# A change to a kernel

A Trainium2 kernel in raw Bass. Each change is traced through the code before it is run; then its result is given, and at the end why.

## The inputs

From the reference program:

~~~python
kernel_name = 'mk_adj_seq_d1_adj_512_18ca49'
_drawn_inputs = setup_inputs
def setup_inputs(seed: int = 0):
    np.random.seed(seed)
    _w = jnp.asarray
    def _rec_inputs():
        import jax
        import jax.numpy as jnp
        _gk = jax.random.key(seed)
        x = -0.0005207 + 1.001 * jax.random.normal(jax.random.fold_in(_gk, 1), (8192, 512), jnp.float32)
        _a = jax.random.bernoulli(jax.random.fold_in(_gk, 2), 0.00195312, (8192, 8192))
        adj = _a.astype(jnp.int32)
        return x, adj
    x, adj = _rec_inputs()
    def _L0_gnn_setup():
        import jax, jax.numpy as jnp
        import numpy as np
        N, DIM = (4096, 512)
        F_OUT = DIM // 8
        HID = int(DIM * 2.0)
        ALPHA = 0.2
        MASK_VAL = -9000000000000000.0
        def _layernorm(x, g, b, eps=1e-05):
            mu = x.mean(-1, keepdims=True)
            var = ((x - mu) ** 2).mean(-1, keepdims=True)
            return (x - mu) * jax.lax.rsqrt(var + eps) * g + b
        key = jax.random.key(seed)
        ks = jax.random.split(key, 8)
        x = jax.random.normal(ks[0], (N, DIM), jnp.float32)
        adj = jax.random.randint(ks[1], (N, N), 0, 2, jnp.int32)
        W = jax.random.normal(ks[2], (DIM, F_OUT), jnp.float32) * 0.1
        a = jax.random.normal(ks[3], (2 * F_OUT, 1), jnp.float32) * 0.1
        fc_w = jax.random.normal(ks[4], (DIM, F_OUT), jnp.float32) * 0.1
        fc_b = jnp.zeros((DIM,), jnp.float32)
        ln1_g = jnp.ones((DIM,), jnp.float32)
        ln1_b = jnp.zeros((DIM,), jnp.float32)
        ln2_g = jnp.ones((DIM,), jnp.float32)
        ln2_b = jnp.zeros((DIM,), jnp.float32)
        fc1_w = jax.random.normal(ks[5], (HID, DIM), jnp.float32) * 0.05
        fc1_b = jnp.zeros((HID,), jnp.float32)
        fc2_w = jax.random.normal(ks[6], (DIM, HID), jnp.float32) * 0.05
        fc2_b = jnp.zeros((DIM,), jnp.float32)
        return dict(x=x, adj=adj, W=W, a=a, fc_w=fc_w, fc_b=fc_b, ln1_g=ln1_g, ln1_b=ln1_b, ln2_g=ln2_g, ln2_b=ln2_b, fc1_w=fc1_w, fc1_b=fc1_b, fc2_w=fc2_w, fc2_b=fc2_b)
    _L0_gnn_all = _L0_gnn_setup()
    _L0_gnn_in = {k: v for k, v in _L0_gnn_all.items() if k in ('W', 'a', 'fc_w', 'fc_b', 'ln1_g', 'ln1_b', 'ln2_g', 'ln2_b', 'fc1_w', 'fc1_b', 'fc2_w', 'fc2_b', )}
    del _L0_gnn_all
    return {
        "x": x,
        "adj": adj,
        "L0_gnn_W": _L0_gnn_in["W"],
        "L0_gnn_a": _L0_gnn_in["a"],
        "L0_gnn_fc_w": _L0_gnn_in["fc_w"],
        "L0_gnn_fc_b": _L0_gnn_in["fc_b"],
        "L0_gnn_ln1_g": _L0_gnn_in["ln1_g"],
        "L0_gnn_ln1_b": _L0_gnn_in["ln1_b"],
        "L0_gnn_ln2_g": _L0_gnn_in["ln2_g"],
        "L0_gnn_ln2_b": _L0_gnn_in["ln2_b"],
        "L0_gnn_fc1_w": _L0_gnn_in["fc1_w"],
        "L0_gnn_fc1_b": _L0_gnn_in["fc1_b"],
        "L0_gnn_fc2_w": _L0_gnn_in["fc2_w"],
        "L0_gnn_fc2_b": _L0_gnn_in["fc2_b"],
    }
def setup_inputs(seed=0):
    import zlib
    import numpy as np
    out = dict(_drawn_inputs(seed))
    spreads = {'L0_gnn_fc_b': (0.0, 0.1),
     'L0_gnn_ln1_g': (1.0, 0.2),
     'L0_gnn_ln1_b': (0.0, 0.1),
     'L0_gnn_ln2_g': (1.0, 0.2),
     'L0_gnn_ln2_b': (0.0, 0.1),
     'L0_gnn_fc1_b': (0.0, 0.1),
     'L0_gnn_fc2_b': (0.0, 0.1)}
    factors = {}
    for name, (base, spread) in spreads.items():
        noise = np.random.default_rng([zlib.crc32(name.encode()), seed]).standard_normal(out[name].shape)
        drawn = base * np.exp(spread * noise) if base else spread * noise
        out[name] = jnp.asarray(drawn.astype(out[name].dtype))
    for name, factor in factors.items():
        out[name] = (out[name] * factor).astype(out[name].dtype)
    return out
~~~

## The kernel

This version passes the check below. Parts that the changes do not touch are left out, as marked.

~~~python
from contextlib import ExitStack
import concourse.bass as bass
from concourse import mybir
F32 = mybir.dt.float32
F32R = mybir.dt.float32r
BF16 = mybir.dt.bfloat16
I32 = mybir.dt.int32
I8 = mybir.dt.int8
U8 = mybir.dt.uint8
U32 = mybir.dt.uint32
FP8 = mybir.dt.float8e4
ALU = mybir.AluOpType
ACT = mybir.ActivationFunctionType
AX_X = mybir.AxisListType.X
RMAX = bass.bass_isa.ReduceOp.max
P = 128
Q = 32
SLOPE = 0.2
# ... lines 19 to 21 left out
EDGE_WORD = 0x40404040
class Steps:
    def __init__(self, eng, sem, before):
        self.eng, self.sem, self.n = eng, sem, before
    def did(self, ins):
        ins.then_inc(self.sem, 1)
        self.n = self.n + 1
    def wait(self):
        self.eng.wait_ge(self.sem, self.n)
def in_register(eng, value):
    return value if isinstance(value, int) else eng.snap(value)
def gat_layer(nc, x, adj, W, a, fc_wT, fc_b, ln1_g, ln1_b, ln2_g, ln2_b, fc1_wT, fc1_b, fc2_wT, fc2_b, out):
    N, D = x.shape
    F = W.shape[1]
    HID = fc1_wT.shape[1]
    KC = D // P
    HC = HID // P
    C1 = F + 1
    PART = 3 * C1
    NB = N // 512
    SUB = 4
    NBL = 16
    STG = 4
    QC = N // 4
    NT = N // P
# ... lines 47 to 52 stand in the diff
    s_dram = nc.dram_tensor("f_src_rows", [1, N], F32).ap()
    with ExitStack() as ctx:
        def sb(name, shape, dt):
            return ctx.enter_context(nc.sbuf_tensor(name, shape, dt))
        def sem(name):
            return ctx.enter_context(nc.semaphore(name))
        uv = sb("uv", [P, NT, 2 * PART], BF16)
        w1h = sb("w1h", [P, KC, HID], F32R)
        w1l = sb("w1l", [P, KC, HID], F32R)
        w2h = sb("w2h", [P, HC, D], F32R)
        w2l = sb("w2l", [P, HC, D], F32R)
        fch = sb("fch", [P, D], F32R)
        fcl = sb("fcl", [P, D], F32R)
        adj_ring = sb("adj_ring", [P, RING, 2048], I32)
        byte_ring = sb("byte_ring", [P, BYTES, 2048], U8)
        edges = sb("edges", [P, 2, 2048], U32)
        signs = sb("signs", [P, CR, 512], U32)
        xrows = sb("xrows", [P, SUB, D], F32)
# ... lines 71 to 76 left out
        srows = sb("srows", [P, 2, 512], F32)
        hcat = sb("hcat", [P, SUB, P], F32R)
        hT = sb("hT", [P, SUB * P], F32R)
        biases = sb("biases", [3, 2, D], BF16)
        ones3 = sb("ones3", [3, P], BF16)
        ident = sb("ident", [P, P], F32)
# ... lines 83 to 88 stand in the diff
        c1 = sb("c1", [P, HC], F32)
        b1c = sb("b1c", [P, HC], F32)
        lnc = sb("lnc", [P, 4, KC], F32)
# ... lines 92 to 101 stand in the diff
        rowp = ctx.enter_context(nc.psum_tensor("rowp", [P, 2, 512], F32))
        turn = ctx.enter_context(nc.psum_tensor("turn", [P, 2, 512], F32))
        whs = edges[:, :, :].bitcast(F32).rearrange("p a b -> p (a b)").rearrange("p (t f) -> p t f", f=F)
        xin = [
            adj_ring[:, 0, :].bitcast(F32), adj_ring[:, 1, :].bitcast(F32),
            xrows[:, :, :].rearrange("p a b -> p (a b)"), work[:, 0:2048],
        ]
        xT = signs[:, :, :].bitcast(F32)
        wx = m_f[:, :, :].rearrange("p a b -> p (a b)")[:, 0:KC * 66].rearrange("p (c f) -> p c f", c=KC)
        wraw = srows[:, 0, 0:KC * F].rearrange("p (c f) -> p c f", c=KC)
        wprod = srows[:, 0, 256:512].rearrange("p (c f) -> p c f", c=KC)
        a_bc = srows[:, 1, 0:2 * F]
        crow = srows[:, 1, 128:194]
        b1rep = xT[:, 3, :].rearrange("p (c m) -> p c m", c=KC)
# ... lines 116 to 123 stand in the diff
        num = work[:, 1544:1804].rearrange("p (s c) -> p s c", s=SUB)
        hp = work[:, 1804:2060].rearrange("p (s c) -> p s c", s=SUB)
# ... lines 126 to 134 stand in the diff
        xin_landed = [sem(f"xin_landed{i}") for i in range(4)]
        stats_step = sem("stats_step")
# ... lines 137 to 144 stand in the diff
        wh_ready = sem("wh_ready")
        table_step = sem("table_step")
        s_stored = sem("s_stored")
        s_landed = sem("s_landed")
        dmax_ready = sem("dmax_ready")
        s_turned = sem("s_turned")
        wsum_done = sem("wsum_done")
        exps_done = sem("exps_done")
        uv_rest = sem("uv_rest")
        uv_part = sem("uv_part")
        srow_landed = sem("srow_landed")
        bias_step = sem("bias_step")
        bias_landed = sem("bias_landed")
# ... lines 158 to 163 stand in the diff
        evac_step = sem("evac_step")
        h_turned = sem("h_turned")
        hT_ready = sem("hT_ready")
# ... lines 167 to 175 left out
        m_ready = sem("m_ready")
        fc2_done = sem("fc2_done")
        out_added = sem("out_added")
# ... lines 179 to 210 stand in the diff
                    sp.wait_ge(x_turned, used)
                    load_xin(4 * i + u, u)
            sp.wait_ge(wh_ready, NBL)
# ... lines 214 to 217 left out
            sp.dma_start(snat, s_dram.rearrange("a (t p) -> (a t) p", p=P)).then_inc(s_landed, 16)
            def load_srows(n):
                sp.dma_start(srows[:, n % 2, :], s_dram[0:1, bass.ds(n * 512, 512)].to_broadcast([P, 512]))\
                  .then_inc(srow_landed, 16)
# ... lines 222 to 232 left out
            def load_w(j):
                src = fc1_wT[P * (j // 2):P * (j // 2) + P, 512 * (j % 2):512 * (j % 2) + 512] if j < 8 \
                    else fc2_wT[P * (j - 8):P * (j - 8) + P, :]
                sp.dma_start(xrows[:, j % 4, :], src).then_inc(w_landed[j % 4], 16)
# ... lines 237 to 240 left out
            def store(m, p):
                sp.dma_start(out[bass.ds(m * 512 + p * 256, 256), :].rearrange("(t p) d -> p t d", p=P),
                             xrows[:, 2 * p:2 * p + 2, :]).then_inc(stored[p], 16)
            def ahead(n, j, last=False):
                if not (last and j >= 8):
                    due = in_register(sp, 16 * n + (j + 9 - RING))
                    sp.wait_ge(bytes_ready, due)
                    load_piece(n + (j + 8) // 16, (j + 8) % 16)
                if j == 4 and not last:
# ... lines 250 to 265 stand in the diff
                m = n - 1
                for j in range(16):
                    ahead(n, j, last)
                    if j == 1 and not first:
                        due = in_register(sp, 2 * n - 2)
                        sp.wait_ge(out_added, due)
                        store(n - 2, 1)
                    if j == 4 and not first:
                        due = in_register(sp, 16 * n - 16)
                        sp.wait_ge(stored[1], due)
                        load_x(n - 1, 1)
                    if j == 9:
                        due = in_register(sp, 2 * n - 1)
                        sp.wait_ge(out_added, due)
                        store(n - 1, 0)
                    if j == 12:
                        due = in_register(sp, 16 * n)
                        sp.wait_ge(stored[0], due)
# ... lines 284 to 288 left out
            sp.wait_ge(out_added, 2 * NB - 2)
            store(NB - 2, 1)
            sp.wait_ge(stored[1], 16 * (NB - 1))
            load_x(NB - 1, 1)
            sp.wait_ge(out_added, 2 * NB - 1)
            store(NB - 1, 0)
            sp.wait_ge(out_added, 2 * NB)
            store(NB - 1, 1)
            for p in range(2):
                sp.wait_ge(stored[p], 16 * NB)
        @block.gpsimd
# ... lines 300 to 319 stand in the diff
                pool.wait_ge(var2_step, g + 1)
# ... lines 321 to 356 stand in the diff
                act.wait_ge(h_turned, m + 1)
                act.activation(hT[:], turn[:, 0, :], ACT.Copy).then_inc(hT_ready, 1)
            def move_h2(m, p):
                for c in range(2):
                    act.wait_ge(h2_turned, 4 * m + (2 * p + c + 1))
                    act.activation(h2h[:, 2 * c:2 * c + 2, :].rearrange("p c i -> p (c i)"), turn[:, c, :], ACT.Copy)\
# ... lines 363 to 368 left out
            def rows(m, j):
# ... lines 370 to 373 left out
                    move_h2(m, p)
                if l >= 4:
                    gelu(m, p, 2 * l - 8)
# ... lines 377 to 382 stand in the diff
                    ahead(n, j)
                    rows(n - 1, j)
            for j in range(16):
                ahead(NB - 1, j, last=True)
                rows(NB - 2, j)
            for j in range(16):
                rows(NB - 1, j)
        @block.tensor
        def _(pe):
            pe.wait_ge(prep_step, 6)
            for c in range(KC):
# ... lines 394 to 400 stand in the diff
                    mm = pe.matmul(rowp[:, u % 2, 66 * k:66 * k + 66], xT[:, k, P * c:P * c + P], wx[:, c, :],
                                   start=(k == 0 and c == 0), stop=(c == KC - 1), skip_group_check=True)
                if k == 3:
# ... lines 404 to 410 stand in the diff
                    mm.then_inc(x_turned, 1)
                    if k:
                        project_x(b, u, k - 1)
                    elif before:
                        project_x(b - 1, u - 1, 3)
                if before:
                    pe.wait_ge(wh_ready, b)
            piece(0, 0, False)
            for u in range(1, 4):
                piece(u, u, True)
            with pe.Fori(1, 4) as i:
# ... lines 422 to 435 stand in the diff
                pe.wait_ge(mask_step, 48 * n + (3 * b + 3))
                pe.sem_inc(masks_taken, 1)
                if isinstance(n, int) and n == 0:
                    pe.wait_ge(uv_part, 6 * (b // 4) + 6)
                for s in range(SUB):
                    for k in range(4):
                        c = 4 * b + k
                        pe.matmul(acc[:, s, 0:PART], eb[:, (b // 4) % 2, b % 4, P * s:P * s + P, k], uv[:, c, 0:PART],
                                  start=(c == 0), stop=(c == NT - 1), skip_group_check=True)
                        mm = pe.matmul(acc[:, s, PART:2 * PART], sbm[:, b % CR, P * s:P * s + P, k],
                                       uv[:, c, PART:2 * PART], start=False, stop=(c == NT - 1), skip_group_check=True)
                mm.then_inc(masks_used, 1)
            def turn_h(m):
                pe.wait_ge(evac_step, EV * m + EV)
                for s in range(SUB):
                    mm = pe.transpose(turn[:, 0, P * s:P * s + P], hcat[:, s, :].bitcast(F32), ident[:])
                mm.then_inc(h_turned, 1)
            def fc(m, p):
# ... lines 454 to 456 left out
                for t in range(2):
# ... lines 458 to 460 left out
                    mm = pe.matmul(rowp[:, t, :], ones3[:], biases[:, 0, :], start=False, stop=True)
                mm.then_inc(fc_done, 1)
            def turn_h2(m, p):
                pe.wait_ge(ln_step, 2 * LN * m + (LN * p + LN))
                for c in range(KC):
# ... lines 466 to 468 left out
                    if c % 2:
                        mm.then_inc(h2_turned, 1)
            def fc1(m, p, h):
# ... lines 472 to 477 left out
                mm.then_inc(fc1_done, 1)
            def fc2(m, p, h):
                pe.wait_ge(m_ready, 16 * m + (8 * p + h + 1))
                for t in range(2):
# ... lines 482 to 484 left out
                    mm = pe.matmul(rowp[:, t, :], lo, w2h[:, h, :], start=False, stop=False)
                    if h == HC - 1:
                        mm = pe.matmul(rowp[:, t, :], ones3[:], biases[:, 1, :], start=False, stop=True)
                if h == HC - 1:
                    mm.then_inc(fc2_done, 1)
# ... lines 490 to 507 left out
            def fc1_bias(j):
                pe.wait_ge(w_landed[j % 4], 16 * (j // 4 + 1))
                for i in range(4):
                    h = 4 * (j % 2) + i
                    mm = pe.matmul(rowp[:, 0, h:h + 1], xrows[:, j % 4, P * i:P * i + P], lnc[:, 3, j // 2:j // 2 + 1],
                                   start=(j == 0 and i == 0), stop=(j >= 6), skip_group_check=True)
                mm.then_inc(c1_done, 1)
            for b in range(16):
# ... lines 516 to 522 stand in the diff
                attend(1, j)
                rows(0, j, first=True)
            with pe.Fori(2, NB) as n:
# ... lines 526 to 528 left out
            for j in range(16):
                rows(NB - 1, j)
            fc2(NB - 1, 1, 6)
            fc2(NB - 1, 1, 7)
# ... lines 533 to 538 stand in the diff
            prep.did(dve.tensor_copy(wx[:, :, 0:F], wraw))
            for i in range(2):
                prep.did(dve.tensor_tensor(wprod, wraw, a_bc[:, F * i:F * i + F].unsqueeze(1).to_broadcast([P, KC, F]),
                                           ALU.mult))
                prep.wait()
                prep.did(dve.tensor_reduce(wx[:, :, F + i:F + i + 1], wprod, AX_X, ALU.add))
                prep.wait()
            for c in range(KC):
                last = dve.tensor_scalar(b1rep[:, c, :], ones[:], lnc[:, 1, c:c + 1], None, ALU.mult)
            prep.did(last)
            dve.wait_ge(prep_sums, 1)
# ... lines 550 to 579 stand in the diff
            def keep_wh(b, u):
                dve.wait_ge(wh_done, b + 1)
                got = rowp[:, u % 2, 0:264].rearrange("p (k f) -> p k f", k=4)
# ... lines 583 to 596 stand in the diff
                    b = 4 * i + u
                    stats(b + 1, i + (u + 1) // 4, (u + 1) % 4)
                    normalise(b, u)
                    keep_wh(b - 1, (u - 1) % 4)
            for u in range(4):
                b = 12 + u
                if u < 3:
                    stats(b + 1, 3, u + 1)
                normalise(b, u)
                keep_wh(b - 1, (u - 1) % 4)
# ... lines 607 to 629 stand in the diff
                        us = u_tab[:, 16 * st:16 * st + 16, v:v + 1]
                        if t == 0:
                            if st:
                                dve.wait_ge(uv_part, at - 1)
                            dve.tensor_copy(uf[v][:, :, F:C1], us)
                            dve.tensor_tensor(uf[v][:, :, 0:F], whs[:, 16 * st:16 * st + 16, :],
                                              us.to_broadcast([P, 16, F]), ALU.mult).then_inc(uv_rest, 1)
                        else:
                            c = PART * v + C1 * (t - 1)
# ... lines 639 to 645 stand in the diff
                if i % SUB == 0 and not (isinstance(n, int) and 16 * n + 4 * st < 8):
                    dve.wait_ge(masks_used, 16 * n + (4 * st - 4))
                g = 4 * (i % SUB)
                dst = edges[:, st % 2, :].rearrange("p (b g r) -> p g b r", b=4, r=Q)[:, g:g + 4, :, :]
                dve.transpose(dst, byte_ring[:, i % BYTES, :].bitcast(U32).rearrange("p (g b w) -> p g b w", g=4, b=4))\
                   .then_inc(turned, 1)
            def masks(n, b):
                at = 48 * n + 3 * b
                if not (isinstance(n, int) and 16 * n + b < CR):
# ... lines 655 to 661 stand in the diff
                st = b // 4
                e = edges[:, st % 2, 512 * (b % 4):512 * (b % 4) + 512]
# ... lines 664 to 676 stand in the diff
                    if not (last and i >= 16):
                        turn_piece(n + i // 16, i % 16)
            def attention_rows(m):
                ev = Steps(dve, evac_step, EV * m)
                dve.wait_ge(masks_used, 16 * m + 16)
                for s in range(SUB):
                    ev.did(dve.tensor_reduce(red[:, s, :, :], accp[:, s, :, :, :], AX_X, ALU.add))
                ev.wait()
                ab = ab_tab[:, bass.ds(4 * m, 4), :].unsqueeze(3).to_broadcast([P, SUB, 2, C1])
                ev.did(dve.tensor_tensor(red, red, ab, ALU.mult))
                ev.wait()
                ev.did(dve.tensor_tensor(num, red[:, :, 0, :], red[:, :, 1, :], ALU.add))
                ev.wait()
                none, total, inverse = den[:, 0, :], den[:, 1, :], den[:, 2, :]
                ev.did(dve.tensor_scalar(none, num[:, :, F], 0.0, None, ALU.is_equal))
                ev.wait()
                ev.did(dve.scalar_tensor_tensor(total, none, float(N), num[:, :, F], ALU.mult, ALU.add))
                ev.wait()
# ... lines 695 to 697 left out
                ev.wait()
                ev.did(dve.tensor_tensor(num[:, :, 0:F], num[:, :, 0:F], hp, ALU.add))
                ev.wait()
                ev.did(dve.tensor_tensor(hp, num[:, :, 0:F], inverse.unsqueeze(2).to_broadcast([P, SUB, F]), ALU.mult))
                ev.wait()
                ev.did(dve.tensor_copy(hcat[:, :, 0:F], hp))
                ev.wait()
                ev.did(dve.tensor_tensor(hcat[:, :, F:2 * F], hp, hcat[:, :, 0:F].bitcast(F32), ALU.subtract))
            def add_out(m, p):
                dve.wait_ge(fc2_done, 2 * m + (p + 1))
                xr = xrows[:, 2 * p:2 * p + 2, :]
                dve.tensor_tensor(xr, rowp[:, :, :], xr, ALU.add).then_inc(out_added, 1)
            def add_attention(m, p):
# ... lines 711 to 715 left out
                ln.wait()
                for t in range(2):
                    ln.did(dve.bn_stats(stat[:, t, :], xrows[:, 2 * p + t, :]))
                ln.wait()
                dve.sem_inc(aggr_begun, 1)
                for t in range(2):
                    ln.did(dve.bn_aggr(mv2[:, t, :], stat[:, t, :]))
            def normalise2(m, p):
                ln = Steps(dve, ln_step, 2 * LN * m + (LN * p + 5))
                dve.wait_ge(rstd2_ready, 2 * m + (p + 1))
                for t in range(2):
                    ln.did(dve.tensor_scalar(xhat[:, t, :], xrows[:, 2 * p + t, :], mv2[:, t, 0:1], rstd2[:, t:t + 1],
                                             ALU.subtract, ALU.mult))
            def low_h2(m, p):
                for c in range(2):
                    dve.wait_ge(h2h_ready, 4 * m + (2 * p + c + 1))
                    dve.tensor_tensor(h2l[:, 2 * c:2 * c + 2, :].rearrange("p c i -> p (c i)"), turn[:, c, :],
                                      h2h[:, 2 * c:2 * c + 2, :].rearrange("p c i -> p (c i)").bitcast(F32),
                                      ALU.subtract).then_inc(h2l_ready, 1)
            def low_m(m, p, h):
                dve.wait_ge(gelu_done, 16 * m + (8 * p + h + 1))
                dve.tensor_tensor(m_l[:, h % 2, :], m_f[:, h % 2, :], m_h[:, h % 2, :].bitcast(F32), ALU.subtract)\
                   .then_inc(m_ready, 1)
            def rows(m, j, first=False):
                p, l = j // 8, j % 8
                if l == 0 and not (first and j == 0):
# ... lines 742 to 795 stand in the diff
def kernel(x, adj, L0_gnn_W, L0_gnn_a, L0_gnn_fc_w, L0_gnn_fc_b, L0_gnn_ln1_g, L0_gnn_ln1_b, L0_gnn_ln2_g,
           L0_gnn_ln2_b, L0_gnn_fc1_w, L0_gnn_fc1_b, L0_gnn_fc2_w, L0_gnn_fc2_b):
    import numpy as np
    import concourse.bacc as bacc
    from concourse import mybir
    from concourse.bass_utils import run_bass_kernel_spmd
    def columns(v):
# ... lines 803 to 813 stand in the diff
    for name in _INS:
        v = np.ascontiguousarray(given[name])
# ... lines 816 to 819 left out
    got = run_bass_kernel_spmd(nc, [arrays], core_ids=[0])
    return got.results[0]["out_rows"]
~~~

## The check

Each version is built for the chip and then run in the instruction-level simulator with its race detector on. The run must end, and the outputs must be finite and agree with the reference within bounds. A version can fail by a data race, a semaphore race, a deadlock, NaN or inf, wrong values, a read of memory that it has not written, or a refusal by the build. The simulator fills memory that was never written with NaN and refuses most reads of bytes that still belong to an earlier tile.

## Change 1, to the kernel above

~~~diff
--- before.py
+++ after.py
@@ -47,6 +47,7 @@
     RING = 2
     BYTES = 2
     CR = 4
+    ACT_K = 2
     EV = 14
     LN = 7
     assert D == 512 and F == 64 and HID == 1024 and N == 8192
@@ -83,6 +84,7 @@
         ones = sb("ones", [P, P], F32)
         wsum = sb("wsum", [P, F], F32)
         s_tab = sb("s_tab", [P, NT], F32)
+        d_tab = sb("d_tab", [P, NT], F32)
         nd_tab = sb("nd_tab", [P, NT], F32)
         u_tab = sb("u_tab", [P, NT, 2], F32)
         ab_tab = sb("ab_tab", [P, NT, 2], F32)
@@ -92,10 +94,12 @@
         stat = sb("stat", [P, 4, 6], F32)
         mv = sb("mv", [P, 2, 4, 2], F32)
         rstd = sb("rstd", [P, 2, 4], F32)
+        shift = sb("shift", [P, 2, 4], F32)
         mv2 = sb("mv2", [P, 2, 2], F32)
         rstd2 = sb("rstd2", [P, 2], F32)
         mhalf = sb("mhalf", [P, 4], F32)
         eps = sb("eps", [P, 4], F32)
+        minus = sb("minus", [P, 4], F32)
         dmax = sb("dmax", [P, 4], F32)
         den = sb("den", [P, 3, SUB], F32)
         acc = ctx.enter_context(nc.psum_tensor("acc", [P, SUB, 512], F32))
@@ -116,8 +120,8 @@
         snat = m_f[0:NT, 0, 0:P]
         t_tab, lt_tab = m_f[:, 1, 128:128 + NT], m_f[:, 1, 192:192 + NT]
         ef = edges[:, :, :].bitcast(F32)
-        brow = ef[0:1, 0, 0:2 * D]
-        bparts = edges[:, :, :].bitcast(BF16)[0:1, 1, 0:6 * D].rearrange("a (t v d) -> a t v d", t=3, v=2)
+        brow = ef[0:16, 0, 0:F]
+        bparts = edges[:, :, :].bitcast(BF16)[0:16, 1, 0:3 * F].rearrange("q (t c) -> q t c", t=3)
         fcs = ef[:, 1, 1536:2048]
         xhat = work[:, 0:1024].rearrange("p (t d) -> p t d", t=2)
         red = work[:, 1024:1544].rearrange("p (s v c) -> p s v c", s=SUB, v=2)
@@ -126,9 +130,11 @@
         uf = [work[:, v * 1040:(v + 1) * 1040].rearrange("p (t c) -> p t c", t=16) for v in range(2)]
         eb = edges[:, :, :].bitcast(FP8).rearrange("p g (b i k) -> p g b i k", b=4, k=4)
         sbm = signs[:, :, :].bitcast(FP8).rearrange("p c (i k) -> p c i k", k=4)
+        sbi = signs[:, :, :].bitcast(I8).rearrange("p c (i k) -> p c i k", k=4)
         sbu = signs[:, :, :].bitcast(U8).rearrange("p c (i k) -> p c i k", k=4)
         accp = acc[:, :, 0:2 * PART].rearrange("p s (v t c) -> p s v c t", v=2, t=3)
         const_landed = sem("const_landed")
+        late_landed = sem("late_landed")
         const_made = sem("const_made")
         prep_step = sem("prep_step")
         prep_sums = sem("prep_sums")
@@ -137,8 +143,10 @@
         aggr_begun = sem("aggr_begun")
         stats_done = sem("stats_done")
         var_step = sem("var_step")
+        exp_table = sem("exp_table")
         rstd_ready = sem("rstd_ready")
         xhat_done = sem("xhat_done")
+        xhat_act = sem("xhat_act")
         x_turned = sem("x_turned")
         xT_ready = sem("xT_ready")
         wh_done = sem("wh_done")
@@ -158,6 +166,8 @@
         piece_landed = [sem(f"piece_landed{i}") for i in range(RING)]
         bytes_ready = sem("bytes_ready")
         turned = sem("turned")
+        act_signs = sem("act_signs")
+        signs_begun = sem("signs_begun")
         mask_step = sem("mask_step")
         masks_taken = sem("masks_taken")
         masks_used = sem("masks_used")
@@ -179,32 +189,35 @@
         stored = [sem(f"stored{i}") for i in range(2)]
         x_landed = [sem(f"x_landed{i}") for i in range(2)]
         w_landed = [sem(f"w_landed{i}") for i in range(4)]
-        w_split = sem("w_split")
+        w_high = sem("w_high")
+        w_low = sem("w_low")
         c1_done = sem("c1_done")
         c1_ready = sem("c1_ready")
-        CONSTS = 16 * 11
+        CONSTS = 16 * 6
         block = ctx.enter_context(nc.Block())
         @block.sync
         def _(sp):
-            sp.dma_start(wraw, W.rearrange("(c p) f -> p c f", p=P)).then_inc(const_landed, 16)
-            sp.dma_start(a_bc, a.to_broadcast([P, 2 * F])).then_inc(const_landed, 16)
-            for i, v in enumerate((ln1_g, ln1_b, ln2_g, ln2_b)):
-                sp.dma_start(lnc[:, i, :], v).then_inc(const_landed, 16)
-            sp.dma_start(b1c[:], fc1_b).then_inc(const_landed, 16)
             def load_xin(b, u):
                 for q in range(4):
                     sp.dma_start(xin[u][Q * q:Q * q + Q, :],
                                  x[bass.ds(QC * q + P * b, P), :].rearrange("(p k) d -> p (k d)", k=4))\
                       .then_inc(xin_landed[u], 16)
-            for u in range(4):
+            load_xin(0, 0)
+            sp.dma_start(wraw, W.rearrange("(c p) f -> p c f", p=P)).then_inc(const_landed, 16)
+            sp.dma_start(a_bc, a.to_broadcast([P, 2 * F])).then_inc(const_landed, 16)
+            for i, v in enumerate((ln1_g, ln1_b, ln2_g, ln2_b)):
+                sp.dma_start(lnc[:, i, :], v).then_inc(const_landed, 16)
+            for u in range(1, 4):
                 load_xin(u, u)
-            sp.dma_start(brow[:, 0:D], fc_b).then_inc(const_landed, 16)
-            sp.dma_start(brow[:, D:2 * D], fc2_b).then_inc(const_landed, 16)
+            sp.dma_start(b1c[:], fc1_b).then_inc(late_landed, 16)
+            sp.dma_start(brow[0:8, :], fc_b).then_inc(late_landed, 16)
+            sp.dma_start(brow[8:16, :], fc2_b).then_inc(late_landed, 16)
             for h in range(2):
-                sp.dma_start(fcs[F * h:F * h + F, :], fc_wT).then_inc(const_landed, 16)
+                sp.dma_start(fcs[F * h:F * h + F, :], fc_wT).then_inc(late_landed, 16)
             sp.wait_ge(bias_step, 5)
             for t in range(3):
-                sp.dma_start(biases[t:t + 1, :, :], bparts[:, t, :, :]).then_inc(bias_landed, 16)
+                sp.dma_start(biases[t:t + 1, :, :].rearrange("a v (q c) -> a (v q) c", c=F), bparts[:, t, :])\
+                  .then_inc(bias_landed, 16)
             with sp.Fori(1, 4) as i:
                 for u in range(4):
                     used = in_register(sp, 16 * i + (4 * u - 12))
@@ -250,16 +263,14 @@
                     made = in_register(sp, 48 * n + 3)
                     sp.wait_ge(mask_step, made)
                     load_srows(n + 1)
+            for j in range(4):
+                load_w(j)
             for j in range(16):
                 ahead(0, j)
-                if j == 0:
-                    sp.wait_ge(x_turned, NT)
-                if j >= 4:
-                    sp.wait_ge(w_split, 2 * (j - 4) + 2)
-                if 4 <= j < 12:
-                    sp.wait_ge(c1_done, j - 3)
-                load_w(j)
-            sp.wait_ge(w_split, 2 * 16)
+                if 1 <= j < 13:
+                    sp.wait_ge(w_low, j)
+                    load_w(j + 3)
+            sp.wait_ge(w_low, 16)
             load_x(0, 0)
             load_x(0, 1)
             def iteration(n, first=False, last=False):
@@ -300,20 +311,34 @@
         def _(pool):
             pool.memset(mhalf[:], -0.5)
             pool.memset(eps[:], EPS)
+            pool.memset(minus[:], -1.0)
             pool.memset(ones[:], 1.0).then_inc(const_made, 1)
             pool.wait_ge(const_made, 1)
             pool.affine_select(out=ident[:], in_=ones[:], compare_op=ALU.is_equal, fill=0.0, base=0,
                                pattern=[[-1, P]], channel_multiplier=1).then_inc(const_made, 1)
-            def rstd_of(b, s):
+            def inverse_of(b, s, used):
                 pool.wait_ge(stats_done, b + 1)
-                pool.tensor_tensor(rstd[:, s, :], mv[:, s, :, 1], eps[:], ALU.add).then_inc(var_step, 1)
-                pool.wait_ge(var_step, b + 1)
-                pool.tensor_tensor(rstd[:, s, :], rstd[:, s, :], mhalf[:], ALU.pow).then_inc(rstd_ready, 1)
-            with pool.Fori(0, NBL // 2) as i:
+                if used:
+                    pool.wait_ge(xhat_act, 2 * b - 2)
+                pool.tensor_tensor(rstd[:, s, :], mv[:, s, :, 1], eps[:], ALU.add)
+                pool.tensor_tensor(shift[:, s, :], mv[:, s, :, 0], minus[:], ALU.mult).then_inc(var_step, 1)
+                pool.wait_ge(var_step, 2 * b + 1)
+                pool.tensor_tensor(rstd[:, s, :], rstd[:, s, :], mhalf[:], ALU.pow).then_inc(var_step, 1)
+                pool.wait_ge(var_step, 2 * b + 2)
+                pool.tensor_tensor(shift[:, s, :], shift[:, s, :], rstd[:, s, :], ALU.mult).then_inc(rstd_ready, 1)
+            for b in range(2):
+                inverse_of(b, b, False)
+            with pool.Fori(1, NBL // 2) as i:
                 for s in range(2):
-                    rstd_of(2 * i + s, s)
-            pool.wait_ge(table_step, 2)
+                    inverse_of(2 * i + s, s, True)
+            pool.wait_ge(table_step, 1)
             pool.partition_all_reduce(dmax[:, 1:2], dmax[:, 0:1], P, RMAX).then_inc(dmax_ready, 1)
+            for j in range(16):
+                pool.wait_ge(w_high, j + 1)
+                hi, lo = (w1h, w1l) if j < 8 else (w2h, w2l)
+                c, cols = (j // 2, slice(512 * (j % 2), 512 * (j % 2) + 512)) if j < 8 else (j - 8, slice(0, D))
+                pool.tensor_tensor(lo[:, c, cols], xrows[:, j % 4, :], hi[:, c, cols].bitcast(F32), ALU.subtract)\
+                    .then_inc(w_low, 1)
             with pool.Fori(0, 2 * NB) as g:
                 pool.wait_ge(ln_step, LN * g + 5)
                 pool.tensor_tensor(rstd2[:], mv2[:, :, 1], eps[:, 0:2], ALU.add).then_inc(var2_step, 1)
@@ -321,36 +346,82 @@
                 pool.tensor_tensor(rstd2[:], rstd2[:], mhalf[:, 0:2], ALU.pow).then_inc(rstd2_ready, 1)
         @block.scalar
         def _(act):
-            act.wait_ge(prep_sums, 1)
+            act.wait_ge(const_made, 1)
+            act.activation(c1[:, 0:4], mhalf[:], ACT.Exp).then_inc(exp_table, 1)
             def move_xT(b, k):
                 act.wait_ge(x_turned, 4 * b + (k + 1))
                 act.activation(xT[:, k, :], turn[:, k % 2, :], ACT.Copy).then_inc(xT_ready, 1)
-            with act.Fori(0, NBL) as b:
+            def piece(b, u, first=False):
+                act.wait_ge(rstd_ready, b + 1)
+                for k in (2, 3):
+                    xt = xin[u][:, D * k:D * k + D]
+                    act.activation(xt, xt, ACT.Identity, scale=rstd[:, u % 2, k:k + 1], bias=shift[:, u % 2, k:k + 1])\
+                       .then_inc(xhat_act, 1)
+                if first:
+                    act.wait_ge(prep_sums, 1)
                 for k in range(4):
                     move_xT(b, k)
+            for u in range(4):
+                piece(u, u, first=(u == 0))
+            with act.Fori(1, 4) as i:
+                for u in range(4):
+                    piece(4 * i + u, u)
             act.wait_ge(table_step, 4)
-            act.activation(u_tab[:, :, 0], nd_tab[:], ACT.Exp, scale=-1.0, bias=dmax[:, 2:3])
-            act.activation(u_tab[:, :, 1], nd_tab[:], ACT.Exp, scale=-SLOPE, bias=dmax[:, 3:4]).then_inc(exps_done, 1)
-            act.wait_ge(table_step, 8)
-            act.activation(ab_tab[:], ab_tab[:], ACT.Exp).then_inc(exps_done, 1)
-            for st in range(STG):
+            act.activation(u_tab[:, :, 0], d_tab[:], ACT.Exp, bias=dmax[:, 2:3])
+            act.activation(u_tab[:, :, 1], d_tab[:], ACT.Exp, scale=SLOPE, bias=dmax[:, 3:4]).then_inc(exps_done, 1)
+            def parts(st):
                 for t in range(3):
                     for v in range(2):
                         act.wait_ge(uv_rest, 6 * st + 2 * t + v + 1)
                         c = PART * v + C1 * t
                         act.activation(uv[:, 16 * st:16 * st + 16, c:c + C1], uf[v], ACT.Copy).then_inc(uv_part, 1)
-            act.activation(rstd[:, 0, :], mhalf[:], ACT.Gelu)
             def to_bytes(n, i):
-                due = n * 16 + (i + 1)
                 slot, at = i % RING, i % BYTES
                 act.wait_ge(piece_landed[slot], 64 * (8 * n + (i // RING + 1)))
                 if not (isinstance(n, int) and n * 16 + i < BYTES):
                     act.wait_ge(turned, 16 * n + (i + 1 - BYTES))
                 act.activation(byte_ring[:, at, :].bitcast(I8), adj_ring[:, slot, :], ACT.Sign, scale=-1.0, bias=0.5)\
                    .then_inc(bytes_ready, 1)
-            for i in range(6):
-                to_bytes(0, i)
+            def take_signs(n, b):
+                if b == 0:
+                    act.wait_ge(srow_landed, 16 * n + 16)
+                if not (isinstance(n, int) and 16 * n + b < CR):
+                    act.wait_ge(masks_used, 16 * n + (b + 1 - CR))
+                    act.sem_inc(signs_begun, 1)
+                for k in range(4 - ACT_K, 4):
+                    last = act.activation(sbi[:, b % CR, :, k], srows[:, n % 2, :], ACT.Sign,
+                                          bias=d_tab[:, 4 * b + k:4 * b + k + 1])
+                last.then_inc(act_signs, 1)
+            parts(0)
+            to_bytes(0, 0)
+            parts(1)
+            to_bytes(0, 1)
+            take_signs(0, 0)
+            to_bytes(0, 2)
+            to_bytes(0, 3)
+            take_signs(0, 1)
+            act.wait_ge(table_step, 8)
+            act.activation(ab_tab[:], ab_tab[:], ACT.Exp).then_inc(exps_done, 1)
+            parts(2)
+            parts(3)
+            to_bytes(0, 4)
+            to_bytes(0, 5)
+            take_signs(0, 2)
+            act.activation(rstd[:, 0, :], mhalf[:], ACT.Gelu)
+            def split_high(j):
+                act.wait_ge(w_landed[j % 4], 16 * (j // 4 + 1))
+                src = xrows[:, j % 4, :]
+                if j < 8:
+                    c, cols = j // 2, slice(512 * (j % 2), 512 * (j % 2) + 512)
+                    gain = lnc[:, 2, c:c + 1]
+                    act.activation(w1h[:, c, cols], src, ACT.Copy, scale=gain)
+                    act.wait_ge(c1_done, j + 1)
+                    act.activation(src, src, ACT.Copy, scale=gain).then_inc(w_high, 1)
+                else:
+                    act.activation(w2h[:, j - 8, :], src, ACT.Copy).then_inc(w_high, 1)
             def ahead(n, j, last=False):
+                if not (last and j >= 13):
+                    take_signs(n + (j + 3) // 16, (j + 3) % 16)
                 if not (last and j >= 10):
                     to_bytes(n + (j + 6) // 16, (j + 6) % 16)
             def move_hT(m):
@@ -377,6 +448,7 @@
                     gelu(m, p, 2 * l - 7)
             for j in range(16):
                 ahead(0, j)
+                split_high(j)
             act.wait_ge(c1_ready, 1)
             with act.Fori(1, NB - 1) as n:
                 for j in range(16):
@@ -394,7 +466,6 @@
                 mm = pe.matmul(rowp[:, 0, 0:66], b1rep[:, c, :], wx[:, c, :], start=(c == 0), stop=(c == KC - 1))
             mm.then_inc(prep_sums, 1)
             pe.wait_ge(prep_step, 11)
-            pe.wait_ge(const_made, 2)
             def project_x(b, u, k):
                 pe.wait_ge(xT_ready, 4 * b + (k + 1))
                 for c in range(KC):
@@ -404,7 +475,10 @@
                     mm.then_inc(wh_done, 1)
             def piece(b, u, before):
                 for k in range(4):
-                    pe.wait_ge(xhat_done, 4 * b + (k + 1))
+                    if k < 2:
+                        pe.wait_ge(xhat_done, 2 * b + (k + 1))
+                    else:
+                        pe.wait_ge(xhat_act, 2 * b + (k - 1))
                     for c in range(KC):
                         at = 512 * k + P * c
                         mm = pe.transpose(turn[:, k % 2, P * c:P * c + P], xin[u][:, at:at + P], ident[:])
@@ -422,14 +496,13 @@
                 for u in range(4):
                     piece(4 * i + u, u, True)
             project_x(NBL - 1, 3, 3)
-            pe.wait_ge(s_landed, 16)
-            pe.transpose(acc[:, 0, 0:NT], snat, ident[0:NT, 0:NT]).then_inc(s_turned, 1)
             pe.wait_ge(wh_ready, NBL)
             for g in range(8):
-                mm = pe.matmul(acc[:, 1, :], ones[:], whs[:, 8 * g:8 * g + 8, :].rearrange("p t f -> p (t f)"),
+                mm = pe.matmul(turn[:, 1, :], ones[:], whs[:, 8 * g:8 * g + 8, :].rearrange("p t f -> p (t f)"),
                                start=(g == 0), stop=(g == 7))
             mm.then_inc(wsum_done, 1)
-            pe.wait_ge(table_step, 9)
+            pe.wait_ge(s_landed, 16)
+            pe.transpose(turn[:, 0, 0:NT], snat, ident[0:NT, 0:NT]).then_inc(s_turned, 1)
             def attend(n, b):
                 if b == 0 and not (isinstance(n, int) and n == 0):
                     pe.wait_ge(evac_step, EV * n + (4 - EV))
@@ -516,7 +589,7 @@
                 attend(0, b)
                 if b < 8:
                     fc1_bias(b)
-            pe.wait_ge(w_split, 32)
+            pe.wait_ge(w_low, 16)
             pe.wait_ge(c1_ready, 1)
             pe.wait_ge(bias_landed, 48)
             for j in range(16):
@@ -533,6 +606,18 @@
         @block.vector
         def _(dve):
             dve.memset(ones3[:], 1.0)
+            def stats(b, i, u):
+                dve.wait_ge(xin_landed[u], 64 * i + 64)
+                for k in range(4):
+                    last = dve.bn_stats(stat[:, k, :], xin[u][:, D * k:D * k + D])
+                last.then_inc(stats_step, 1)
+                dve.wait_ge(stats_step, b + 1)
+                dve.sem_inc(aggr_begun, 1)
+                for k in range(4):
+                    last = dve.bn_aggr(mv[:, u % 2, k, :], stat[:, k, :])
+                last.then_inc(stats_done, 1)
+                dve.wait_ge(stats_done, b + 1)
+            stats(0, 0, 0)
             dve.wait_ge(const_made, 2)
             dve.wait_ge(const_landed, CONSTS)
             prep = Steps(dve, prep_step, 0)
@@ -550,30 +635,9 @@
             prep.did(dve.tensor_copy(crow, rowp[:, 0, 0:66]))
             for c in range(KC):
                 prep.did(dve.tensor_scalar(wx[:, c, :], wx[:, c, :], lnc[:, 0, c:c + 1], None, ALU.mult))
-            bias = Steps(dve, bias_step, 0)
-            dve.tensor_copy(fch[:], fcs)
-            bias.did(dve.tensor_copy(bparts[:, 0, :, :].rearrange("a v d -> a (v d)"), brow))
-            bias.wait()
-            dve.tensor_tensor(fcl[:], fcs, fch[:].bitcast(F32), ALU.subtract)
-            for t in range(2):
-                bias.did(dve.tensor_tensor(brow, brow, bparts[:, t, :, :].rearrange("a v d -> a (v d)"), ALU.subtract))
-                bias.wait()
-                bias.did(dve.tensor_copy(bparts[:, t + 1, :, :].rearrange("a v d -> a (v d)"), brow))
-                bias.wait()
-            def stats(b, i, u):
-                dve.wait_ge(xin_landed[u], 64 * i + 64)
-                for k in range(4):
-                    last = dve.bn_stats(stat[:, k, :], xin[u][:, D * k:D * k + D])
-                last.then_inc(stats_step, 1)
-                dve.wait_ge(stats_step, b + 1)
-                dve.sem_inc(aggr_begun, 1)
-                for k in range(4):
-                    last = dve.bn_aggr(mv[:, u % 2, k, :], stat[:, k, :])
-                last.then_inc(stats_done, 1)
-                dve.wait_ge(stats_done, b + 1)
             def normalise(b, u):
                 dve.wait_ge(rstd_ready, b + 1)
-                for k in range(4):
+                for k in range(2):
                     xt = xin[u][:, D * k:D * k + D]
                     dve.tensor_scalar(xt, xt, mv[:, u % 2, k, 0:1], rstd[:, u % 2, k:k + 1], ALU.subtract, ALU.mult)\
                        .then_inc(xhat_done, 1)
@@ -583,14 +647,27 @@
                 dve.tensor_tensor(whs[:, bass.ds(4 * b, 4), :], got[:, :, 0:F],
                                   crow[:, 0:F].unsqueeze(1).to_broadcast([P, 4, F]), ALU.add)
                 dve.tensor_scalar(s_tab[:, bass.ds(4 * b, 4)], got[:, :, F], crow[:, F:F + 1], None, ALU.add)
-                dve.tensor_scalar(nd_tab[:, bass.ds(4 * b, 4)], got[:, :, F + 1], crow[:, F + 1:F + 2], -1.0,
-                                  ALU.add, ALU.mult).then_inc(wh_ready, 1)
-            stats(0, 0, 0)
-            dve.wait_ge(bias_landed, 48)
+                dve.tensor_scalar(d_tab[:, bass.ds(4 * b, 4)], got[:, :, F + 1], crow[:, F + 1:F + 2], None,
+                                  ALU.add).then_inc(wh_ready, 1)
+            def split_small():
+                bias = Steps(dve, bias_step, 0)
+                dve.wait_ge(late_landed, 16 * 5)
+                dve.tensor_copy(fch[:], fcs)
+                bias.did(dve.tensor_copy(bparts[:, 0, :], brow))
+                bias.wait()
+                dve.tensor_tensor(fcl[:], fcs, fch[:].bitcast(F32), ALU.subtract)
+                for t in range(2):
+                    bias.did(dve.tensor_tensor(brow, brow, bparts[:, t, :], ALU.subtract))
+                    bias.wait()
+                    bias.did(dve.tensor_copy(bparts[:, t + 1, :], brow))
+                    bias.wait()
             for u in range(4):
                 stats(u + 1, (u + 1) // 4, (u + 1) % 4)
                 normalise(u, u)
-                if u:
+                if u == 0:
+                    split_small()
+                    dve.wait_ge(bias_landed, 48)
+                else:
                     keep_wh(u - 1, u - 1)
             with dve.Fori(1, 3) as i:
                 for u in range(4):
@@ -607,23 +684,12 @@
             keep_wh(15, 3)
             dve.wait_ge(wh_ready, NBL)
             tab = Steps(dve, table_step, 0)
-            tab.did(dve.tensor_reduce(dmax[:, 0:1], nd_tab[:], AX_X, ALU.min))
-            tab.wait()
-            tab.did(dve.tensor_scalar(dmax[:, 0:1], dmax[:, 0:1], -1.0, None, ALU.mult))
+            tab.did(dve.tensor_reduce(dmax[:, 0:1], d_tab[:], AX_X, ALU.max))
+            tab.did(dve.tensor_scalar(nd_tab[:], d_tab[:], -1.0, None, ALU.mult))
             dve.wait_ge(dmax_ready, 1)
             tab.did(dve.tensor_scalar(dmax[:, 2:3], dmax[:, 1:2], -1.0, HEADROOM, ALU.mult, ALU.add))
             tab.did(dve.tensor_scalar(dmax[:, 3:4], dmax[:, 1:2], -SLOPE, HEADROOM, ALU.mult, ALU.add))
-            dve.wait_ge(s_turned, 1)
-            tab.did(dve.tensor_scalar(t_tab, acc[:, 0, 0:NT], dmax[:, 1:2], None, ALU.add))
-            tab.wait()
-            tab.did(dve.scalar_tensor_tensor(lt_tab, t_tab, SLOPE, t_tab, ALU.mult, ALU.max))
-            tab.wait()
-            tab.did(dve.tensor_tensor(ab_tab[:, :, 0], t_tab, lt_tab, ALU.subtract))
-            tab.did(dve.scalar_tensor_tensor(ab_tab[:, :, 1], t_tab, SLOPE, lt_tab, ALU.mult, ALU.subtract))
-            dve.wait_ge(wsum_done, 1)
-            tab.did(dve.tensor_reduce(wsum[:], acc[:, 1, :].rearrange("p (t f) -> p f t", f=F), AX_X, ALU.add))
-            dve.wait_ge(exps_done, 1)
-            for st in range(STG):
+            def uv_rows(st):
                 for t in range(3):
                     for v in range(2):
                         at = 6 * st + 2 * t + v
@@ -639,7 +705,17 @@
                             dve.wait_ge(uv_part, at - 1)
                             dve.tensor_tensor(uf[v], uf[v], uv[:, 16 * st:16 * st + 16, c:c + C1], ALU.subtract)\
                                .then_inc(uv_rest, 1)
-            dve.wait_ge(uv_rest, 6 * STG)
+                dve.wait_ge(uv_rest, 6 * st + 6)
+            def row_tables():
+                dve.wait_ge(s_turned, 1)
+                tab.did(dve.tensor_scalar(t_tab, turn[:, 0, 0:NT], dmax[:, 1:2], None, ALU.add))
+                tab.wait()
+                tab.did(dve.scalar_tensor_tensor(lt_tab, t_tab, SLOPE, t_tab, ALU.mult, ALU.max))
+                tab.wait()
+                tab.did(dve.tensor_tensor(ab_tab[:, :, 0], t_tab, lt_tab, ALU.subtract))
+                tab.did(dve.scalar_tensor_tensor(ab_tab[:, :, 1], t_tab, SLOPE, lt_tab, ALU.mult, ALU.subtract))
+                dve.wait_ge(wsum_done, 1)
+                tab.did(dve.tensor_reduce(wsum[:], turn[:, 1, :].rearrange("p (t f) -> p f t", f=F), AX_X, ALU.add))
             def turn_piece(n, i):
                 st = i // SUB
                 dve.wait_ge(bytes_ready, 16 * n + (i + 1))
@@ -655,7 +731,7 @@
                     dve.wait_ge(masks_used, 16 * n + (b + 1 - CR))
                 if b == 0:
                     dve.wait_ge(srow_landed, 16 * n + 16)
-                for k in range(4):
+                for k in range(4 - ACT_K):
                     last = dve.tensor_scalar(sbu[:, b % CR, :, k], srows[:, n % 2, :], nd_tab[:, 4 * b + k:4 * b + k + 1],
                                              float(EDGE_BYTE), ALU.is_lt, ALU.mult)
                 last.then_inc(mask_step, 1)
@@ -664,13 +740,16 @@
                 sg = signs[:, b % CR, :]
                 if b % 4 == 0:
                     dve.wait_ge(turned, 16 * n + (4 * st + 4))
+                dve.wait_ge(act_signs, 16 * n + (b + 1))
                 dve.wait_ge(mask_step, at + 1)
-                dve.tensor_tensor(sg, e, sg, ALU.bitwise_and).then_inc(mask_step, 1)
+                dve.scalar_tensor_tensor(sg, e, EDGE_WORD, sg, ALU.bitwise_and, ALU.bitwise_and).then_inc(mask_step, 1)
                 dve.wait_ge(mask_step, at + 2)
                 dve.scalar_tensor_tensor(e, e, EDGE_WORD, sg, ALU.bitwise_and, ALU.bitwise_xor).then_inc(mask_step, 1)
-            def ahead(n, j, last=False):
+            def ahead(n, j, last=False, between=None):
                 if j % 4 == 2 and not (last and j >= 11):
                     turn_piece(n + (j + 5) // 16, (j + 5) % 16)
+                if j % 8 == 2 and between is not None:
+                    between()
                 if not (last and j >= 14):
                     masks(n + (j + 2) // 16, (j + 2) % 16)
                 for i in {0: (j + 4, j + 5), 1: (j + 5,)}.get(j % 4, ()):
@@ -742,54 +821,44 @@
                     add_out(m if j else m - 1, 0 if j else 1)
                 if l == 1:
                     add_attention(m, p)
-                if l == 2:
-                    normalise2(m, p)
                 if l == 3:
                     low_h2(m, p)
                 if l >= 4:
                     low_m(m, p, 2 * l - 8)
                     low_m(m, p, 2 * l - 7)
-            def split_w(j):
-                dve.wait_ge(w_landed[j % 4], 16 * (j // 4 + 1))
-                src = xrows[:, j % 4, :]
-                if j < 8:
-                    c, cols = j // 2, slice(512 * (j % 2), 512 * (j % 2) + 512)
-                    gain = lnc[:, 2, c:c + 1]
-                    dve.tensor_scalar(w1h[:, c, cols], src, gain, None, ALU.mult).then_inc(w_split, 1)
-                    dve.wait_ge(w_split, 2 * j + 1)
-                    dve.scalar_tensor_tensor(w1l[:, c, cols], src, gain, w1h[:, c, cols].bitcast(F32),
-                                             ALU.mult, ALU.subtract).then_inc(w_split, 1)
-                else:
-                    dve.tensor_copy(w2h[:, j - 8, :], src).then_inc(w_split, 1)
-                    dve.wait_ge(w_split, 2 * j + 1)
-                    dve.tensor_tensor(w2l[:, j - 8, :], src, w2h[:, j - 8, :].bitcast(F32), ALU.subtract)\
-                       .then_inc(w_split, 1)
+            dve.wait_ge(exps_done, 1)
+            uv_rows(0)
+            uv_rows(1)
             for i in range(4):
                 turn_piece(0, i)
             masks(0, 0)
+            row_tables()
             masks(0, 1)
+            uv_rows(2)
+            uv_rows(3)
             for j in range(16):
                 ahead(0, j)
-                split_w(j)
                 if j == 8:
                     dve.wait_ge(c1_done, 8)
                     dve.tensor_tensor(c1[:], rowp[:, 0, 0:HC], b1c[:], ALU.add).then_inc(c1_ready, 1)
             dve.wait_ge(exps_done, 2)
             attention_rows(0)
             for j in range(16):
-                ahead(1, j)
+                ahead(1, j, between=lambda: normalise2(0, j // 8))
                 rows(0, j, first=True)
             attention_rows(1)
             with dve.Fori(2, NB - 1) as n:
                 for j in range(16):
-                    ahead(n, j)
+                    ahead(n, j, between=lambda: normalise2(n - 1, j // 8))
                     rows(n - 1, j)
                 attention_rows(n)
             for j in range(16):
-                ahead(NB - 1, j, last=True)
+                ahead(NB - 1, j, last=True, between=lambda: normalise2(NB - 2, j // 8))
                 rows(NB - 2, j)
             attention_rows(NB - 1)
             for j in range(16):
+                if j % 8 == 2:
+                    normalise2(NB - 1, j // 8)
                 rows(NB - 1, j)
             add_out(NB - 1, 1)
 _INS = ["x", "adj", "W", "a", "fc_wT", "fc_b", "ln1_g", "ln1_b", "ln2_g", "ln2_b", "fc1_wT", "fc1_b", "fc2_wT", "fc2_b"]
@@ -803,11 +872,11 @@
         return np.asarray(v).reshape(-1, 128).T
     given = dict(
         x=x, adj=adj, W=L0_gnn_W, a=np.asarray(L0_gnn_a).reshape(1, -1),
-        fc_wT=np.asarray(L0_gnn_fc_w).T, fc_b=np.asarray(L0_gnn_fc_b).reshape(1, -1),
+        fc_wT=np.asarray(L0_gnn_fc_w).T, fc_b=np.asarray(L0_gnn_fc_b).reshape(8, -1),
         ln1_g=columns(L0_gnn_ln1_g), ln1_b=columns(L0_gnn_ln1_b),
         ln2_g=columns(L0_gnn_ln2_g), ln2_b=columns(L0_gnn_ln2_b),
         fc1_wT=np.asarray(L0_gnn_fc1_w).T, fc1_b=columns(L0_gnn_fc1_b),
-        fc2_wT=np.asarray(L0_gnn_fc2_w).T, fc2_b=np.asarray(L0_gnn_fc2_b).reshape(1, -1),
+        fc2_wT=np.asarray(L0_gnn_fc2_w).T, fc2_b=np.asarray(L0_gnn_fc2_b).reshape(8, -1),
     )
     nc = bacc.Bacc("TRN2", target_bir_lowering=False, num_devices=1)
     arrays, args = {}, []
~~~

### Trace

1. The diff, hunk by hunk.
 - Buffers: `ACT_K`; `d_tab`, `shift`, `minus`. `brow`/`bparts` move to 16 partitions inside `edges`; `sbi` is an int8 view of `signs`.
 - Semaphores: `late_landed`, `exp_table`, `xhat_act`, `act_signs`, `signs_begun`; `w_split` becomes `w_high`/`w_low`.
 - SP: constants reordered, `CONSTS` 96, weight loads paced by `w_low`.
 - Pool: `inverse_of`, then the low halves of the weights.
 - ACT: half the input normalisation, half the sign bytes, the high halves, a new interleaving.
 - PE: two-source waits; the `whs` sum and the `snat` transpose go to `turn` instead of `acc`; the waits on `const_made` and `table_step` 9 go.
 - DVE: `stats(0,0,0)` first, `split_small`, `uv_rows`, `row_tables` after `masks(0, 0)`, `normalise2` earlier.
 - Host: biases as (8, 64).

2. Constants. `const_landed` gets wraw, a_bc and four lnc: 6*16 = 96. `late_landed` gets b1c, two biases and two fcs: 80, which is `16 * 5`. `stats(0, 0, 0)` needs `xin_landed[0]` at 64, and `load_xin(0, 0)` is issued first. Counts close.

3. Biases. `brow` is floats 0..63 of `edges[:,0]` and `bparts` floats 0..95 of `edges[:,1]`. Can `whs` overwrite them early? `keep_wh(0, 0)` comes after `dve.wait_ge(bias_landed, 48)`. `bias_step` reaches 1 + 2*2 = 5, SP's wait. Row order (v q) matches 8 rows of fc_b followed by 8 of fc2_b. The destination view is [1, 16, 64] against a [16, 64] source; element order agrees, and whether the builder wants equal ranks is not shown.

4. Input normalisation, b = 0. Pool adds eps and negates the mean; `var_step` goes to 1, the pow to 2, the product gives `rstd_ready` 1. ACT Identity gives x*rstd - mean*rstd on k = 2, 3; DVE does k = 0, 1. PE waits `xhat_done` 2b+1, 2b+2 and `xhat_act` 2b+1, 2b+2. For b = 2 pool overwrites slot 0 after `xhat_act` 2, which is piece 0's pair; DVE's reads of that slot precede `stats_done` 3 on its queue. For b = 15 the wait is 28, pieces 0..13. The slot is safe.

5. `b1rep` is `xT[:, 3, :]`. ACT's first move waits `prep_sums` 1 in `piece(..., first=True)`, so PE has read it. PE's use of `ident` is ordered by `prep_step` 11, since DVE waited `const_made` 2 before prep. The dummy Exp into `c1` reads `mhalf`, whose memset precedes the counted one on Pool; DVE's real write of `c1` comes far behind ACT's progress. Closed.

6. Tables. `table_step`: max 1, nd_tab 2, the dmax columns 3 and 4, t 5, lt 6, ab 7 and 8, wsum 9. Pool waits 1, ACT 4 and 8. The Exp arguments equal the old ones with `d_tab` for `-nd_tab`.

7. `turn` as new destination. Bank 1 last held piece 15's k = 3, copied before `xT_ready` 64, which `project_x(NBL - 1, 3, 3)` waits for. The next PE write to `turn` is `turn_h(0)`, behind `evac_step`, hence behind `row_tables` on DVE. PSUM side closes.

8. The source of that sum. PE reads `whs[:, 8 * g:8 * g + 8, :]` for g = 0..7, all 64 tiles. `whs` is `edges` itself: 64*64 = 4096 floats, tiles 0..31 in `edges[:, 0]`, tiles 32..63 in `edges[:, 1]`. In the old DVE stream `dve.wait_ge(wsum_done, 1)` stood before all the uv work and before `turn_piece`. Where is it now? Inside `row_tables()`. The new DVE order is `uv_rows(0)`, `uv_rows(1)`, `turn_piece(0, 0..3)`, `masks(0, 0)`, then `row_tables()`.

9. `turn_piece(0, 0)` has st = 0, so its `dst` is in `edges[:, st % 2, :]` = `edges[:, 0]`. DVE's own reads of tiles 0..31 end with `uv_rows(1)`, so the split respects DVE and leaves tiles 32..63 for later. Does anything make it follow PE's sum over tiles 0..31?
 - Its waits: `bytes_ready` 1; the `masks_used` wait is skipped because 16*0 + 0 < 8.
 - `bytes_ready` comes from ACT `to_bytes(0, 0)`, which waits `piece_landed`; the `turned` wait is skipped for i < 2.
 - ACT before that waits `table_step` 4 and `uv_rest` 1..6, all DVE counts. Those rest on `dmax_ready` from Pool, which waits `table_step` 1.
 - DVE's `uv_rows` waits only `exps_done`, `uv_part` and `uv_rest`.
 - The latest PE event in this chain is `wh_done` 16, issued by `project_x(15, 3, 3)`, before the sum.
 The sum's completion is announced by `wsum_done`, and PE's following event is `s_turned`; both are first waited for in `row_tables`.

10. Could SP supply the missing edge? Its printed path waits `wh_ready` 16, then stores and loads s. `s_landed` orders SP before PE, not the reverse. Lines 214 to 217 and 222 to 232, which include the first piece loads, are left out; no printed line there waits on the sum. DVE's `masks(0, 0)` also rewrites `edges[:, 0]` before `row_tables`, after `act_signs` 1; `take_signs(0, 0)` waits only `srow_landed` 16, again no PE event.

11. In time, eight matmuls probably end before two uv groups and four pieces. The Trainium skill's overview page says engines run in parallel and synchronise only through semaphores, so duration is no ordering. This is an unordered PE read against a DVE write.

12. Sign bytes. ACT writes k = 2, 3 as sign(s + d): -1 is 0xFF, +1 is 0x01; masked with 0x40 they give 0x40 for s < nd, like DVE's bytes, and 0 otherwise. `(e & EDGE_WORD) & sg` handles both. DVE and ACT write different bytes of a word. `load_srows(n + 1)` follows `mask_step` 48n+3, which includes `act_signs` 16n+1 and so ACT's reads of round n-1. Closed.

13. Cycles. ACT order: parts 0, byte 0, parts 1, byte 1, signs 0, bytes 2 and 3, signs 1, then `table_step` 8. DVE reaches step 8 needing bytes 0..3 and signs 0; signs 1 is before the wait. In the first round ACT `split_high(7)` waits `c1_done` 8, from `attend(0, 7)`, from `masks(0, 7)` at DVE j = 5, with signs 7 taken at ACT j = 4. SP at j = 12 waits `w_low` 12, fed by `split_high(11)`. No cycle found.

14. Weights: w1h is rounded(src*gain); src is then scaled in place after `c1_done` j+1, and Pool subtracts after `w_high` j+1. `load_w(j + 3)` follows `w_low` j, freeing that slot. `normalise2(m, p)` runs at j % 8 = 2, after `add_attention` at l = 1. Both hold.

15. Weighing: the counts and values traced agree with the old arithmetic. The one fault is the displaced `wsum_done` wait: DVE rewrites `edges[:, 0]` while PE's sum over `whs` has no ordering against it. Values would likely be right in time, so the forecast is a race report rather than wrong numbers; the remaining doubts are an edge in an omitted SP line and the rank of the bias DMA.

Verdict before the run: it fails with a data race (chance of passing: 19 in 100).

### Result

The version failed with a data race.

~~~text
RaceCondition: Single-core race (core 0)
WRITE(edges) without proper synchronization with prior op READ(edges) which is PE instruction #517, but this WRITE is only synchronized with PE instructions through #516.
Prior Instruction I-2436 :  PE Matmult wait:S[wh_ready]>=16 out=[dt.float32@turn_set+512:[[1024, 128], [1, 512]]] in=[dt.float32@edges_set:[[4096, 128], [1, 512]], dt.float32@ones_set:[[128, 128], [1, 128]]] start_tensor_calc=True stop_tensor_calc=False tile_size=(128, 128) tile_position=(0, 0) 
Current Instruction I-5717 : DVE StreamTranspose wait:S[bytes_ready]>=1 out=[dt.uint32@edges_set:[[4096, 128], [32, 4], [512, 4], [1, 32]]] in=[dt.uint32@byte_ring_set:[[1024, 128], [1, 512]]]  update:S[turned]++1
~~~

## Trying a fix

Steps 8 to 11 found this fault. PE instruction #517 is the first matmul of the sum over `whs`; the DVE transpose I-5717, waiting only for `bytes_ready` 1, is `turn_piece(0, 0)` writing `edges`, ordered after PE only through #516. A repair can supply `wsum_done` 1 before that first piece.

~~~diff
--- before.py
+++ after.py
@@ -830,4 +830,5 @@
             uv_rows(0)
             uv_rows(1)
+            dve.wait_ge(wsum_done, 1)
             for i in range(4):
                 turn_piece(0, i)
~~~

The last matmul of the sum raises `wsum_done`, so all eight reads of `whs` precede `turn_piece(0, 0)` and every later write to `edges`. PE reaches it from `wh_ready` 16 alone, so no cycle arises; the later wait in `row_tables` stays harmless. Remaining risk is a fault the first one hid, such as DVE and ACT writing separate bytes of `signs`, or an ordering in omitted lines. None was found in the printed code, so passing is likelier than not. Chance of passing: 77 in 100.

The patched version passed the check.

The run confirms that the added `wsum_done` wait removes the reported race and brings no deadlock in the simulator; the patched version was not run on a chip. The patch cures the fault. It takes back the overlap of PE's sum with the transposes into `edges`, which was the race, and with `masks(0, 0)` behind them, and keeps the rest of change 1. The wait in `row_tables` is now redundant, so moving it up would have served as well.

## Why change 1 failed

The rule, from the Trainium skill's overview, is that engines order only through semaphores. Before the change, `dve.wait_ge(wsum_done, 1)` stood ahead of all uv work and all transposes, and so protected `whs`. One wait covers all eight reads, because the increment rides on the last matmul and matmuls complete in program order, as the skill's PSUM page says.

On a chip nothing enforces the missing order, so a late PE would sum edge bytes into `wsum`; actual corruption there is not run.

The trace in hindsight. Steps 8 and 9 decided it, and both hold.

Step 10 said of `take_signs(0, 0)` that it "waits only `srow_landed` 16, again no PE event". That srows load is issued by SP on lines left out, so its ordering is not visible; the result does not depend on it, since `turn_piece` comes first.

The patched version also settles step 15's doubt about the bias DMA's rank, and bears out step 13's finding of no cycle, for the simulator.

To carry over. When a change delays a block that contains a semaphore wait, list every later access that the wait used to cover, reads as well as writes, on that engine and on engines that it signals, including accesses through another name of the same buffer, as `edges` and `whs` are here. Each one that conflicts with the awaited work needs that wait or another ordering.
